# A change to a kernel

A Trainium2 kernel in raw Bass. Each change is traced through the code before it is run; then its result is given, and at the end why.

## The inputs

The reference program's inputs, by name, type and shape:

~~~text
x: float32 [4, 512, 512]
ctx_512: float32 [4, 512, 128]
mask_SxS2_bk1: bool [512, 512]
mask_BxS2_bf0: bool [4, 512]
g_xattn: float32 [1]
g_ffn: float32 [1]
L0_xattn_Wq: float32 [128, 128]
L0_xattn_bq: float32 [128]
L0_xattn_Wk: float32 [128, 128]
L0_xattn_bk: float32 [128]
L0_ffn_Wg: float32 [8, 512]
L0_ffn_W1: float32 [8, 256, 512]
L0_ffn_W2: float32 [8, 512, 256]
L0_ffn_W3: float32 [8, 256, 512]
L0_ffn_bias: float32 [8]
~~~

## The kernel

This version passes the check below. Parts that the changes do not touch are left out, as marked.

~~~python
from contextlib import ExitStack
import concourse.bass as bass
from concourse import mybir
F32 = mybir.dt.float32
F32R = mybir.dt.float32r
BF16 = mybir.dt.bfloat16
U8 = mybir.dt.uint8
I32 = mybir.dt.int32
U32 = mybir.dt.uint32
ALU = mybir.AluOpType
ACT = mybir.ActivationFunctionType
AX_X = mybir.AxisListType.X
ds = bass.ds
P = 128
EPS = 1e-5
MASKED = -1e30
LOWEST = -1e29
SCRATCH = 2048
SPARE = 2 * P
def flamingo_routed_block(nc, x, ctx_t, wqk_t, bqk, gains_bias, attn_mask, key_mask, wg_t, w13, w2, out):
    B, S, D = x.shape
    E = w13.shape[1]
    KC = D // P
    NT = S // P
    TOK = B * S
    TILES = TOK // P
    FC = w2.shape[2] // D
    F = FC * P
    W13 = KC * 2 * F
    W2 = FC * D
    REGION = TOK
    LIST = 2 * TILES + E - 1
    XR = 6
    XG = 3
    GROUPS = (7, 5, 4)
    START = (0, 7, 12)
    END = (7, 12, 16)
    MOST = max(GROUPS)
    SEGMENTS = (7, 10, LIST - 17)
    FIRST = (0, 7, 17, LIST)
    READY = (7, 12, TILES)
    UNITS = 3 * E
    PIECE = W13 // 2
    SPLITS = (1, 1, 2, 2, 1, 2, 1, 2, 1, 1, 1, 2, 1, 1, 2, 1)
    LO_BY_POOL = (0, 1, 2, 4, 6, 7, 9, 10)
    LOADS = {1: (2,), 2: (3,), 3: (4,), 5: (5,), 6: (6,), 7: (7,), 8: (8, 9), 9: (10,), 10: (11,), 11: (12, 13), 12: (14,),
             13: (15,)}
    SCATTERS = {9: (0, 0, 5), 10: (0, 5, 8), 11: (0, 8, 11), 12: (0, 11, 14)}
    SCATTERS_FIRST = 10
    LATE_SCATTERS = {0: (1, 0, 4), 1: (1, 4, 7), 2: (1, 7, 10), 5: (2, 0, 2), 6: (2, 2, 3), 7: (2, 3, 4), 8: (2, 4, 5), 9: (2, 5, 6),
                     10: (2, 6, 7), 11: (2, 7, 8)}
    SPINS = 5
    CLOSER = 24
    WARM = 7
    SLOT_SEMS = 16
    ROWS = (E - 1) * REGION + LIST * P
    RPP = ROWS // P
    assert (B, S, D, E, FC) == (4, 512, 512, 8, 2) and ROWS % P == 0
    with ExitStack() as ctx:
        def sb(name, shape, dt=F32):
            return ctx.enter_context(nc.sbuf_tensor(name, shape, dt))
        def psum(name):
            return ctx.enter_context(nc.psum_tensor(name, [P, 512], F32))
        def sem(name):
            return ctx.enter_context(nc.semaphore(name))
        ctx.enter_context(nc.allow_low_precision(reason="sums of small whole numbers"))
        xn_rows = nc.dram_tensor("xn_rows", [TOK + SPARE, D], F32)
        table = nc.dram_tensor("slot_table", [ROWS, 2], I32)
# ... lines 69 to 71 left out
        w2_hi = sb("w2_hi", [P, E * W2], F32R)
# ... lines 73 to 75 left out
        gate = rows[:, XG + 1].rearrange("p (r s) -> p r s", r=2)
        xt_hi = sb("xt_hi", [P, 2, KC, P], F32R)
        xt_lo = sb("xt_lo", [P, 2, KC, P], F32R)
        gt_hi = sb("gt_hi", [P, F], F32R)
        gt_lo = sb("gt_lo", [P, F], F32R)
        slot = sb("slot", [P, LIST, 2], I32)
        first_phase = w2_hi[:].bitcast(F32)
        def early(first, n):
            return first_phase[:, first * D:(first + n) * D]
# ... lines 85 to 96 left out
        bqk_sb = sb("bqk_sb", [P, 2])
        wg_sb = sb("wg_sb", [P, KC, E])
        gb_sb = sb("gb_sb", [P, 2 + E])
        ident = sb("ident", [P, P])
        ident_bf = sb("ident_bf", [P, P], BF16)
        earlier = sb("earlier", [P, P], BF16)
        ones = sb("ones", [P, P], BF16)
        before = sb("before", [P, E, E], BF16)
# ... lines 105 to 154 left out
        ps_s = bank[0:2]
        ps_neg, ps_t, ps_early, ps_q, ps_k, ps_l = bank[2:]
        ps_pos = (ps_early[:, 0:(MOST + 1) * E], ps_q[:, 0:(MOST + 1) * E], ps_l[:, 2 * P:2 * P + (MOST + 1) * E])
        ps_h = bank[0:2]
# ... lines 159 to 187 left out
        s_tg = sem("s_tg")
        s_qk = sem("s_qk")
        s_attn_neg = sem("s_attn_neg")
        s_exp = sem("s_exp")
        s_sq = sem("s_sq")
        s_xt = sem("s_xt")
        s_hi = sem("s_hi")
# ... lines 195 to 230 left out
        RT = 6
        WT = 11
        LS = 14
        CONSTS = 13
        EXPERTS_LISTED = (1, 4, 7)
        ROWS_LISTED = (2, 5, 8)
        LANDED_LISTED = (3, 6, 9)
        def segment(i):
            return sum(i >= first for first in FIRST[1:-1])
        def group_ending(tile):
            return END.index(tile + 1) if tile + 1 in END else None
        def units_in(step):
            done = sum(SPLITS[:step])
            return range(done, done + SPLITS[step])
        def raw(unit):
            first, n = (w13_lo, unit) if unit < 2 * E else (w2_lo, unit - 2 * E)
            return first[:, n * PIECE:(n + 1) * PIECE].bitcast(F32)
        def high(unit):
            first, n = (w13_hi, unit) if unit < 2 * E else (w2_hi, unit - 2 * E)
            return first[:, n * PIECE:(n + 1) * PIECE]
        def low(unit):
            first, n = (w13_lo, unit) if unit < 2 * E else (w2_lo, unit - 2 * E)
            return first[:, n * PIECE:(n + 1) * PIECE]
        def lo_by_dve(unit):
            return unit not in LO_BY_POOL
        def x_row(tile):
            return rows[:, (tile + 2) % XR]
        def y_row(i):
            return rows[:, XG + 2 * (i % 2)]
        def normed_row(tile):
            if tile == TILES - 1:
                return x_row(TILES - 3)
            return early(15, 1) if tile % 2 == 0 else early(13, 1)
        def normed_columns(tile):
            row = x_row(TILES - 1) if tile == TILES - 1 else early(12, 1)
            return row.rearrange("p (k s) -> p k s", k=KC)
        block = ctx.enter_context(nc.Block())
        @block.sync
        def _(sp):
            def load_ctx(b):
                if b > 0:
                    sp.wait_ge(s_proj, 2 * b)
                sp.dma_start(ctx_sb[:], ctx_t[b]).then_inc(s_ctx_in, 16)
            def load_x(tile):
                b, t = divmod(tile, NT)
                sp.dma_start(x_row(tile), x[b, t * P:(t + 1) * P, :]).then_inc(s_x_in[tile % XR], 16)
            def store_x1(tile):
                sp.wait_ge(s_x1, tile + 1)
                sp.dma_start(out[SPARE + tile * P:SPARE + (tile + 1) * P, :], x_row(tile)).then_inc(s_x1_out[tile % XR], 16)
            def store_xn(tile):
                sp.wait_ge(s_xn, tile + 1)
                sp.dma_start(xn_rows[SPARE + tile * P:SPARE + (tile + 1) * P, :], normed_row(tile)).then_inc(s_xn_out[tile % 2], 16)
            def reuse_x(tile):
                sp.wait_ge(s_x1_out[tile % XR], 16 * (tile // XR + 1))
                load_x(tile + XR)
            def load_slots(i):
                if i >= SLOT_SEMS:
                    sp.wait_ge(s_slot_in[i % SLOT_SEMS], 16 * (i // SLOT_SEMS))
                if i >= FIRST[2] + 4:
                    sp.wait_ge(s_x, i - 8)
                column = sp.value_load(list_row[0:1, i:i + 1], min_val=0, max_val=RPP - 1)
                sp.dma_start(slot[:, i:i + 1, :], by_place[:, ds(column, 1), :]).then_inc(s_slot_in[i % SLOT_SEMS], 16)
            def listed(k):
                sp.wait_ge(s_list, ROWS_LISTED[k])
                for g, n in enumerate(GROUPS):
                    if END[g] <= READY[k]:
                        sp.wait_ge(s_entry_out[g], 16 * 2 * n)
# ... lines 298 to 354 left out
            def row_done(tile):
                pool.wait_ge(s_xn, tile + 1)
                pool.wait_ge(s_x1_out[tile % XR], 16 * (tile // XR + 1))
            def normed(tile):
                col = slice(tile % NT, tile % NT + 1)
                if tile == TILES - 1:
                    row_done(TILES - 3)
                elif tile >= 2:
                    pool.wait_ge(s_xpose, tile - 1)
                    pool.wait_ge(s_xn_out[tile % 2], 16 * (tile // 2))
                pool.wait_ge(s_rstd, tile + 4)
                pool.wait_ge(s_nmean, tile + 1)
                pool.tensor_scalar(normed_row(tile), x_row(tile), nmean2[:, col], rstds[:, (tile + 3) % NT, 1:2],
                                   ALU.add, ALU.mult).then_inc(s_xn, 1)
            def split_lo(unit):
                pool.wait_ge(s_hi, unit + 1)
                pool.tensor_tensor(low(unit), raw(unit), high(unit).bitcast(F32), ALU.subtract).then_inc(s_lo_pool, 1)
            def enter_slots(g, first, last):
                pool.wait_ge(s_slots, 2 * g + 2)
                if g == 0:
                    pool.wait_ge(s_start_out, 80)
                for t, c in ((n // 2, n % 2) for n in range(first, last)):
                    pool.indirect_dma_start(
                        out=table[:, :], out_offset=bass.IndirectOffsetOnAxis(ap=slot_index[:, g % 2, t, c:c + 1], axis=0),
                        in_=entry[:, START[g] + t, c, :], in_offset=None).then_inc(s_entry_out[g], 16)
# ... lines 380 to 469 left out
        def _(act):
            def project(b):
                for i, (bank_, to) in enumerate(((ps_q, q_sb), (ps_k, k_sb))):
                    act.wait_ge(s_proj, 2 * b + i + 1)
                    if b > 0 and i == 0:
                        act.wait_ge(s_scores, b * NT)
                    act.activation(to, bank_[:], ACT.Identity, bias=bqk_sb[:, i:i + 1]).then_inc(s_qk, 1)
            def exponentials(tile):
                t = tile % NT
                act.wait_ge(s_nb, tile + 1)
                act.activation(ps_s[tile % 2][:], prob, ACT.Exp, bias=nbias[:, t:t + 1],
                               scale=rstds[:, t, 0:1], accum_out=prob_sum[:, t:t + 1]).then_inc(s_exp, 1)
            def squares(tile):
                t = tile % NT
                act.wait_ge(s_x1, tile + 1)
                act.activation(ps_s[tile % 2][:], x_row(tile), ACT.Square, bias=sum2[:, t:t + 1], scale=-float(D),
                               accum_out=sqsum2[:, t:t + 1]).then_inc(s_sq, 1)
                act.activation(nmean2[:, t:t + 1], sum2[:, t:t + 1], ACT.Copy, scale=-1.0 / D).then_inc(s_nmean, 1)
            def transposed(tile):
                act.wait_ge(s_xpose, tile + 1)
                if tile >= 1:
                    act.wait_ge(s_logits, tile)
                if tile == TILES - 1:
                    row_done(TILES - 1)
                act.copy(normed_columns(tile).rearrange("p k s -> p (k s)"), ps_t[:]).then_inc(s_xt, 1)
# ... lines 495 to 516 left out
            def router_tanh(g):
                n = GROUPS[g]
                act.wait_ge(s_logits, END[g])
                if g > 0:
                    act.wait_ge(s_wt, WT * g)
                act.activation(sig[:, 0:n].rearrange("p t e -> p (t e)"), ps_l[:, 0:n * E], ACT.Tanh,
                               scale=0.5).then_inc(s_lt, 1)
            def gathered_hi(i):
                act.wait_ge(s_x, i + 1)
                if i >= 2:
                    act.wait_ge(s_h, i - 1)
                act.copy(xt_hi[:, i % 2].rearrange("p k s -> p (k s)"), ps_x[i % 2][:]).then_inc(s_xhi, 1)
            def hidden_tanh(i):
                act.wait_ge(s_h, i + 1)
                if i >= 2:
                    act.wait_ge(s_g, i - 1)
                elif i == 0:
                    row_done(TILES - 2)
                act.activation(gate[:, i % 2, :], ps_h[i % 2][:, 0:F], ACT.Tanh, scale=0.5).then_inc(s_th, 1)
            def weighted_rows(i):
                act.wait_ge(s_o, i + 1)
                if i >= 2:
                    act.wait_ge(s_add[i % 2], 16 * (i // 2))
                else:
                    row_done(TILES - 3 + 2 * i)
                    if i == 0:
                        act.wait_ge(s_xpose, TILES)
                        act.wait_ge(s_xn_out[1], 16 * (TILES // 2))
                    else:
                        act.wait_ge(s_logits, TILES)
                act.activation(y_row(i), ps_o[i % 2][:], ACT.Copy, scale=slot[:, i, 1:2].bitcast(F32)).then_inc(s_y, 1)
            def row_done(tile):
                act.wait_ge(s_xn, tile + 1)
                act.wait_ge(s_x1_out[tile % XR], 16 * (tile // XR + 1))
            def load_weights(n):
                e = n % E
                to, of, width = (w13_lo, w13, W13) if n < E else (w2_lo, w2, W2)
                act.dma_start(to[:, e * width:(e + 1) * width].bitcast(F32), of[:, e, :]).then_inc(s_w_in[e], 16)
# ... lines 555 to 611 left out
        def _(dve):
            def first_stats(tile):
                col = slice(tile % NT, tile % NT + 1)
                dve.wait_ge(s_x_in[tile % XR], 16 * (tile // XR + 1))
                dve.bn_stats(bn1[:, tile % NT, :], x_row(tile)).then_inc(s_bn1, 1)
                dve.wait_ge(s_bn1, tile + 1)
                dve.bn_aggr(mv1[:, tile % NT, :], bn1[:, tile % NT, :]).then_inc(s_mv1, 1)
            def scores(tile):
                t = tile % NT
                dve.wait_ge(s_scores, tile + 1)
                dve.scalar_tensor_tensor(out=prob, in0=x_row(tile), scalar=mv1[:, t, 0:1],
                                         in1=ps_s[tile % 2][:], op0=ALU.subtract, op1=ALU.mult).then_inc(s_z, 1)
                dve.wait_ge(s_z, tile + 1)
                dve.wait_ge(s_neg, tile + 1)
                dve.tensor_tensor_reduce(prob, prob, ps_neg[:], 1.0, LOWEST, ALU.add,
                                         ALU.max, zmax[:, t:t + 1]).then_inc(s_zmax, 1)
            def score_bias(tile):
                t = tile % NT
                dve.wait_ge(s_zmax, tile + 1)
                dve.wait_ge(s_rstd, tile + 1)
                dve.tensor_scalar(nbias[:, t:t + 1], zmax[:, t:t + 1], rstds[:, t, 0:1], -1.0, ALU.mult,
                                  ALU.mult).then_inc(s_nb, 1)
            def residual(tile):
                t = tile % NT
                col = slice(t, t + 1)
                row = x_row(tile)
                dve.wait_ge(s_exp, tile + 1)
                dve.reciprocal(rden[:, col], prob_sum[:, col]).then_inc(s_rden, 1)
                dve.wait_ge(s_rden, tile + 1)
                dve.tensor_scalar(rgain[:, col], rden[:, col], tg[:, 0:1], None, ALU.mult).then_inc(s_rgain, 1)
                dve.wait_ge(s_rgain, tile + 1)
                dve.scalar_tensor_tensor(out=row, in0=ps_s[tile % 2][:], scalar=rgain[:, col], in1=row, op0=ALU.mult,
                                         op1=ALU.add, accum_out=sum2[:, col]).then_inc(s_x1, 1)
            def rank_step(g, step, instruction):
                instruction.then_inc(s_rt, 1)
                dve.wait_ge(s_rt, RT * g + step)
            def router_ranks(g):
                n = GROUPS[g]
                full = [P, n, E, E]
                gate_bias = gb_sb[:, 2:2 + E].unsqueeze(1).to_broadcast([P, n, E])
                other = sc[:, 0:n].unsqueeze(2).to_broadcast(full)
                own = sc[:, 0:n].unsqueeze(3).to_broadcast(full)
                above = compared[:, 0, 0:n]
                ties = compared[:, 1, 0:n]
                dve.wait_ge(s_lt, g + 1)
                if g > 0:
                    dve.wait_ge(s_slots, 2 * g)
                rank_step(g, 1, dve.tensor_scalar(sig[:, 0:n], sig[:, 0:n], 0.5, 0.5, ALU.mult, ALU.add))
                rank_step(g, 2, dve.tensor_tensor(sc[:, 0:n], sig[:, 0:n], gate_bias, ALU.add))
                dve.tensor_tensor(above, other, own, ALU.is_gt).then_inc(s_rt, 1)
                rank_step(g, 4, dve.tensor_tensor(ties, other, own, ALU.is_equal))
                rank_step(g, 5, dve.tensor_tensor(ties, ties, before[:].unsqueeze(1).to_broadcast(full), ALU.mult))
                rank_step(g, 6, dve.tensor_tensor(above, above, ties, ALU.add))
                dve.tensor_reduce(rank[:, 0:n], above, AX_X, ALU.add).then_inc(s_chosen, 1)
                dve.wait_ge(s_chosen, 3 * g + 1)
                dve.tensor_scalar(chosen[:, START[g]:END[g], :], rank[:, 0:n], 2.0, None, ALU.is_lt).then_inc(s_chosen, 1)
                if g > 0:
                    dve.wait_ge(s_pos, g)
                    dve.tensor_reduce(chosen_sum[:], chosen[:, 0:START[g], :].rearrange("p t e -> p e t"), AX_X,
                                      ALU.add).then_inc(s_chosen, 1)
                else:
                    dve.memset(chosen_sum[:], 0.0).then_inc(s_chosen, 1)
            def weight_step(g, step, instruction):
                instruction.then_inc(s_wt, 1)
                dve.wait_ge(s_wt, WT * g + step)
            def router_weights(g):
                n = GROUPS[g]
                both = [P, n, 2, E]
                weight_step(g, 1, dve.scalar_tensor_tensor(out=wts[:, 0:n], in0=rank[:, 0:n], scalar=2.0, in1=sig[:, 0:n],
                                                           op0=ALU.is_lt, op1=ALU.mult))
                weight_step(g, 2, dve.tensor_reduce(wsum[:, 0:n], wts[:, 0:n], AX_X, ALU.add))
                weight_step(g, 3, dve.reciprocal(wrec[:, 0:n], wsum[:, 0:n]))
                dve.scalar_tensor_tensor(out=wts[:, 0:n], in0=wts[:, 0:n], scalar=half_gain[:],
                                         in1=wrec[:, 0:n].unsqueeze(2).to_broadcast([P, n, E]), op0=ALU.mult,
                                         op1=ALU.mult).then_inc(s_wt, 1)
                weight_step(g, 5, dve.tensor_tensor(is_choice[:, 0:n], rank[:, 0:n].unsqueeze(2).to_broadcast(both),
                                                    choice[:].unsqueeze(1).to_broadcast(both), ALU.is_equal))
                weight_step(g, 6, dve.tensor_tensor(parts[:, 0:n], is_choice[:, 0:n],
                                                    wts[:, 0:n].unsqueeze(2).to_broadcast(both), ALU.mult))
                dve.tensor_reduce(entry[:, START[g]:END[g], :, 1].bitcast(F32), parts[:, 0:n], AX_X,
                                  ALU.add).then_inc(s_slots, 1)
            one = slice(0, 1)
            def list_step(k, step, instruction):
                instruction.then_inc(s_ls, 1)
                dve.wait_ge(s_ls, LS * k + step)
            def router_slots(g):
                n = GROUPS[g]
                last = g == len(GROUPS) - 1
                counts = ps_pos[g][one, n * E:(n + 1) * E].unsqueeze(2).to_broadcast([1, E, TILES])
                edges = tile_edge[one, 0:TILES] if last else tile_edge[one, 1:TILES + 1]
                dve.wait_ge(s_pos, g + 1)
                weight_step(g, 7, dve.tensor_tensor(slots_all[:, 0:n],
                                                    ps_pos[g][:, 0:n * E].rearrange("p (t e) -> p t e", t=n),
                                                    region_start[:].unsqueeze(1).to_broadcast([P, n, E]), ALU.add))
                if END[g] in READY:
                    list_step(READY.index(END[g]), 1,
                              dve.tensor_tensor(full_tiles[one], counts, edges.unsqueeze(1).to_broadcast([1, E, TILES]),
                                                ALU.is_gt if last else ALU.is_ge))
                dve.wait_ge(s_slots, 2 * g + 1)
                weight_step(g, 8, dve.tensor_tensor(parts[:, 0:n], is_choice[:, 0:n],
                                                    slots_all[:, 0:n].unsqueeze(2).to_broadcast([P, n, 2, E]), ALU.mult))
                if g >= 2:
                    dve.wait_ge(s_entry_out[g - 2], 16 * 2 * GROUPS[g - 2])
                weight_step(g, 9, dve.tensor_reduce(slot_of[:, 0:n], parts[:, 0:n], AX_X, ALU.add))
                weight_step(g, 10, dve.tensor_scalar(place[:, 0:n], slot_of[:, 0:n], P - 1, None, ALU.bitwise_and))
                weight_step(g, 11, dve.scalar_tensor_tensor(out=by_tile[:, 0:n], in0=place[:, 0:n], scalar=float(P * RPP - 1),
                                                            in1=slot_of[:, 0:n], op0=ALU.mult, op1=ALU.add))
                dve.tensor_scalar(slot_index[:, g % 2, 0:n], by_tile[:, 0:n], 1.0 / P, None, ALU.mult).then_inc(s_slots, 1)
            def list_tiles(k):
                n, first = SEGMENTS[k], FIRST[k]
                tiles = slice(first, first + n)
                each = [1, n, E - 1]
                list_step(k, 2, dve.tensor_reduce(n_tiles[one], full_tiles[one], AX_X, ALU.add))
                list_step(k, 3, dve.tensor_tensor(unused[one], n_tiles[one], used[one, k, :], ALU.subtract))
                list_step(k, 4, dve.tensor_tensor_scan(tiles_up_to[one], ones_row[one], unused[one], 0.0, ALU.mult, ALU.add))
                list_step(k, 5, dve.tensor_tensor(passed[one, 0:n], position[one, 0:n].unsqueeze(2).to_broadcast(each),
                                                  tiles_up_to[one, 0:E - 1].unsqueeze(1).to_broadcast(each), ALU.is_ge))
                dve.tensor_reduce(list_expert[one, tiles], passed[one, 0:n], AX_X, ALU.add).then_inc(s_list, 1)
                list_step(k, 6, dve.tensor_tensor(row_step[one], used[one, k, 1:E], n_tiles[one, 0:E - 1], ALU.subtract))
                list_step(k, 7, dve.tensor_scalar(row_step[one], row_step[one], float(REGION // P), None, ALU.add))
                dve.wait_ge(s_list, EXPERTS_LISTED[k])
                list_step(k, 8, dve.tensor_tensor(passed[one, 0:n], passed[one, 0:n],
                                                  row_step[one].unsqueeze(1).to_broadcast(each), ALU.mult))
                list_step(k, 9, dve.tensor_scalar(first_row[one, 0:n], position[one, 0:n], used[one, k, 0:1], None,
                                                  ALU.add))
                list_step(k, 10, dve.tensor_reduce(row_sum[one, 0:n], passed[one, 0:n], AX_X, ALU.add))
                dve.tensor_tensor(list_row[one, tiles], row_sum[one, 0:n], first_row[one, 0:n], ALU.add).then_inc(s_list, 1)
                begin = max(first, 1)
                behind, m = slice(begin, first + n), first + n - begin
                dve.wait_ge(s_list, ROWS_LISTED[k])
                list_step(k, 11, dve.tensor_tensor(row_sum[one, 0:m], list_expert[one, behind],
                                                   list_expert[one, begin - 1:first + n - 1], ALU.not_equal))
                dve.scalar_tensor_tensor(out=list_landed[one, behind], in0=row_sum[one, 0:m], scalar=16.0,
                                         in1=landed_base[one, begin - 1:first + n - 1], op0=ALU.mult,
                                         op1=ALU.add).then_inc(s_list, 1)
                if k + 1 < len(SEGMENTS):
                    list_step(k, 12, dve.tensor_scalar(taken[one], tiles_up_to[one], float(n), None, ALU.min))
                    list_step(k, 13, dve.tensor_tensor(used[one, k + 1, :], used[one, k, :], taken[one], ALU.add))
                    list_step(k, 14, dve.tensor_tensor(used[one, k + 1, 1:E], used[one, k + 1, 1:E], taken[one, 0:E - 1],
                                                       ALU.subtract))
            def gathered_lo(i):
                dve.wait_ge(s_xhi, i + 1)
                dve.tensor_tensor(xt_lo[:, i % 2].rearrange("p k s -> p (k s)"), ps_x[i % 2][:],
                                  xt_hi[:, i % 2].rearrange("p k s -> p (k s)").bitcast(F32),
                                  ALU.subtract).then_inc(s_xlo, 1)
            def gate_rows(i):
                dve.wait_ge(s_th, i + 1)
                dve.scalar_tensor_tensor(out=gate[:, i % 2, :], in0=gate[:, i % 2, :], scalar=1.0, in1=ps_h[i % 2][:, 0:F],
                                         op0=ALU.add, op1=ALU.mult).then_inc(s_gate, 1)
                dve.wait_ge(s_gate, i + 1)
                dve.tensor_tensor(gate[:, i % 2, :], gate[:, i % 2, :], ps_h[i % 2][:, F:2 * F], ALU.mult).then_inc(s_gated, 1)
            def gated_transposed(i):
                dve.wait_ge(s_g, i + 1)
                if i > 0:
                    dve.wait_ge(s_o, i)
                dve.tensor_copy(gt_hi[:], ps_g[:, 0:F]).then_inc(s_gt, 1)
                dve.wait_ge(s_gt, 2 * i + 1)
                dve.tensor_tensor(gt_lo[:], ps_g[:, 0:F], gt_hi[:].bitcast(F32), ALU.subtract).then_inc(s_gt, 1)
            def split_lo(unit):
                dve.wait_ge(s_hi, unit + 1)
                dve.tensor_tensor(low(unit), raw(unit), high(unit).bitcast(F32), ALU.subtract).then_inc(s_lo_dve, 1)
            dve.wait_ge(s_numbers, 1)
            dve.tensor_scalar(table_start[:, :, 0], slot_number, SPARE - 1, None,
                              ALU.bitwise_and).then_inc(s_table_start, 1)
            dve.wait_ge(s_key_in, 16)
            dve.tensor_scalar(key_neg, key_u8, MASKED, None, ALU.mult).then_inc(s_key_neg, 1)
            dve.wait_ge(s_const, CONSTS)
            dve.tensor_copy(ident_bf[:], ident[:]).then_inc(s_ident_bf, 1)
            first_stats(0)
            first_stats(1)
            first_stats(2)
            for step in range(TILES):
                scores(step)
                score_bias(step)
                if step == 1:
                    dve.tensor_scalar(half_gain[:], tg[:, 1:2], 0.5, None, ALU.mult).then_inc(s_hg, 1)
                    dve.wait_ge(s_hg, 1)
                if step > 0:
                    for unit in units_in(step - 1):
                        if lo_by_dve(unit):
                            split_lo(unit)
                if step + 3 < TILES:
                    first_stats(step + 3)
                if step == 0:
                    dve.wait_ge(s_tg, 2)
                residual(step)
                if step == END[0] + 1:
                    router_ranks(0)
                    router_weights(0)
                    router_slots(0)
                elif step == END[0] + 2:
                    list_tiles(0)
            gathered_lo(0)
            router_ranks(1)
            gathered_lo(1)
            router_weights(1)
            router_slots(1)
            for i in range(LIST):
                gate_rows(i)
                if 0 < i <= CLOSER:
                    gated_transposed(i - 1)
                if i + 2 < LIST:
                    gathered_lo(i + 2)
                if i == 0:
                    for unit in range(UNITS - 3, UNITS):
                        split_lo(unit)
                elif i == 2:
                    list_tiles(1)
                elif i == 3:
                    router_ranks(2)
                elif i == 4:
                    router_weights(2)
                    router_slots(2)
                elif i == 7:
                    list_tiles(2)
                elif i >= CLOSER:
                    gated_transposed(i)
        @block.tensor
        def _(pe):
            def project(b):
                pe.wait_ge(s_ctx_in, 16 * (b + 1))
                if b > 0:
                    pe.wait_ge(s_qk, 2 * b)
                for i, bank_ in enumerate((ps_q, ps_k)):
                    pe.matmul(bank_[:], wqk_sb[:, i * P:(i + 1) * P], ctx_sb, start=True, stop=True).then_inc(s_proj, 1)
            def scores(tile):
                b, t = divmod(tile, NT)
                pe.wait_ge(s_qk, 2 * b + 2)
                if tile >= 2:
                    pe.wait_ge(s_sq, tile - 1)
                pe.matmul(ps_s[tile % 2][:], q_sb[:, t * P:(t + 1) * P], k_sb, start=True, stop=True).then_inc(s_scores, 1)
            def masks(tile):
                b, t = divmod(tile, NT)
                if tile > 0:
                    pe.wait_ge(s_zmax, tile)
                if b == 0:
                    pe.wait_ge(s_attn_neg, t + 1)
                pe.matmul(ps_neg[:], ident_bf[:], attn_neg[:, t, :], start=True, stop=False)
                pe.matmul(ps_neg[:], ident_bf[0:B, b:b + 1].to_broadcast([B, P]), key_neg, start=False,
                          stop=True).then_inc(s_neg, 1)
            def spin(projected):
                pe.wait_ge(s_qk, 2 * projected)
                for _ in range(SPINS):
                    pe.matmul(ps_k[:], ident_bf[:], attn_neg[:, 0, :], start=True, stop=True)
            def transpose(tile):
                pe.wait_ge(s_xn, tile + 1)
                if tile >= 1:
                    pe.wait_ge(s_xt, tile)
                for k in range(KC):
                    mm = pe.transpose(ps_t[:, k * P:(k + 1) * P], normed_row(tile)[:, k * P:(k + 1) * P], ident[:])
                mm.then_inc(s_xpose, 1)
            def logits(tile):
                g = sum(tile >= end for end in END)
                t = tile - START[g]
                pe.wait_ge(s_xt, tile + 1)
                if t == 0 and g > 0:
                    pe.wait_ge(s_lt, g)
                for k in range(KC):
                    mm = pe.matmul(ps_l[:, t * E:(t + 1) * E], normed_columns(tile)[:, k, :], wg_sb[:, k, :], start=(k == 0),
                                   stop=(k == KC - 1))
                mm.then_inc(s_logits, 1)
            def positions(g):
                n, start = GROUPS[g], START[g]
                where = ps_pos[g]
                counts = where[:, n * E:(n + 1) * E]
                pe.wait_ge(s_chosen, 3 * g + 3)
                pe.wait_ge(s_slots, 2 * g)
                if g == 1:
                    pe.wait_ge(s_qk, 2 * B)
                pe.matmul(counts, ones[:], chosen_sum[:], start=True, stop=False)
                for t in range(n):
                    pe.matmul(counts, ones[:], chosen[:, start + t, :], start=False, stop=(t == n - 1))
                pe.matmul(where[:, 0:n * E], earlier[:], chosen[:, start:start + n, :].rearrange("p t e -> p (t e)"),
                          start=True, stop=False)
                for t in range(n - 1):
                    after = n - 1 - t
                    pe.matmul(where[:, (t + 1) * E:n * E].rearrange("p (t e) -> p t e", e=E), ones[:],
                              chosen[:, start + t, :].unsqueeze(1).to_broadcast([P, after, E]), start=False, stop=False)
                pe.matmul(where[:, 0:n * E].rearrange("p (t e) -> p t e", e=E), ones[:],
                          chosen_sum[:].unsqueeze(1).to_broadcast([P, n, E]), start=False,
                          stop=True).then_inc(s_pos, 1)
            def expert(i):
                if i in FIRST:
                    pe.wait_ge(s_list, EXPERTS_LISTED[segment(i)])
                return pe.value_load(list_expert[0:1, i:i + 1], min_val=0, max_val=E - 1)
            def gathered(i):
                pe.wait_ge(s_xg_in[i % XG], 16 * (i // XG + 1))
                if i >= 2:
                    pe.wait_ge(s_xlo, i - 1)
                elif i == 1:
                    pe.wait_ge(s_qk, 2 * B)
                else:
                    pe.wait_ge(s_slots, 2)
                    pe.wait_ge(s_ls, 1)
                for k in range(KC):
                    mm = pe.transpose(ps_x[i % 2][:, k * P:(k + 1) * P], xg[:, i % XG, k * P:(k + 1) * P], ident[:])
                mm.then_inc(s_x, 1)
            def hidden(i, e):
                pe.wait_ge(s_xlo, i + 1)
                if i >= 2:
                    pe.wait_ge(s_gated, i - 1)
                else:
                    pe.wait_ge(s_sq, TILES - 1 + i)
                for k in range(KC):
                    hi = w13_hi[:, ds(e * W13 + k * 2 * F, 2 * F)]
                    lo = w13_lo[:, ds(e * W13 + k * 2 * F, 2 * F)]
                    pe.matmul(ps_h[i % 2][:], xt_hi[:, i % 2, k, :], hi, start=(k == 0), stop=False)
                    pe.matmul(ps_h[i % 2][:], xt_hi[:, i % 2, k, :], lo, start=False, stop=False)
                    mm = pe.matmul(ps_h[i % 2][:], xt_lo[:, i % 2, k, :], hi, start=False, stop=(k == KC - 1))
                mm.then_inc(s_h, 1)
            def gate_transpose(i):
                pe.wait_ge(s_gated, i + 1)
                if i > 0:
                    pe.wait_ge(s_gt, 2 * i)
                for c in range(FC):
                    mm = pe.transpose(ps_g[:, c * P:(c + 1) * P], gate[:, i % 2, c * P:(c + 1) * P], ident[:])
                mm.then_inc(s_g, 1)
            def output(i, e):
                pe.wait_ge(s_gt, 2 * i + 2)
                if i >= 2:
                    pe.wait_ge(s_y, i - 1)
                elif i == 1:
                    pe.wait_ge(s_xt, TILES)
                else:
                    pe.wait_ge(s_lo_dve, sum(lo_by_dve(unit) for unit in range(UNITS)))
                    pe.wait_ge(s_slots, 4)
                for c in range(FC):
                    cols = slice(c * P, (c + 1) * P)
                    hi = w2_hi[:, ds(e * W2 + c * D, D)]
                    lo = w2_lo[:, ds(e * W2 + c * D, D)]
                    pe.matmul(ps_o[i % 2][:], gt_hi[:, cols], hi, start=(c == 0), stop=False)
                    pe.matmul(ps_o[i % 2][:], gt_hi[:, cols], lo, start=False, stop=False)
                    mm = pe.matmul(ps_o[i % 2][:], gt_lo[:, cols], hi, start=False, stop=(c == FC - 1))
                mm.then_inc(s_o, 1)
            pe.wait_ge(s_set, 1)
            zeros = zero_rows.bitcast(BF16)
            for _ in range(WARM):
                pe.matmul(ps_l[:], zeros[:, 0:P], zeros[:, 0:512], start=True, stop=True)
            pe.wait_ge(s_wqk_in, 16)
            project(0)
            pe.wait_ge(s_const, CONSTS)
            pe.wait_ge(s_ident_bf, 1)
            pe.wait_ge(s_key_neg, 1)
            scores(0)
            masks(0)
            pe.wait_ge(s_wg_in, 16)
            projected = 1
            for step in range(TILES):
                if step + 1 < TILES:
                    scores(step + 1)
                if 2 <= step <= END[0] + 2:
                    transpose(step - 2)
                if step == END[0] + 2:
                    positions(0)
                if step + 1 < TILES:
                    masks(step + 1)
                if step > END[0] + 2:
                    transpose(step - 2)
                if step == TILES - 1:
                    gathered(0)
                if step % NT == 2 and step // NT + 1 < B:
                    project(step // NT + 1)
                    projected += 1
                elif step < TILES - 1 and step != END[0] + 1:
                    spin(projected)
                if step >= 2:
                    logits(step - 2)
            gathered(1)
            pe.wait_ge(s_lo_pool, len(LO_BY_POOL))
            pe.wait_ge(s_lo_dve, sum(lo_by_dve(unit) for unit in range(2 * E)))
            experts = [expert(0)]
            for i in range(LIST):
                hidden(i, experts[i])
                if i + 1 < LIST:
                    experts.append(expert(i + 1))
                if i == 0:
                    positions(1)
                    transpose(TILES - 2)
                    gathered(2)
                    logits(TILES - 2)
                elif i == 1:
                    transpose(TILES - 1)
                    gathered(3)
                    gate_transpose(0)
                elif i < CLOSER:
                    if i == 2:
                        logits(TILES - 1)
                    output(i - 2, experts[i - 2])
                    gathered(i + 2)
                    if i == 4:
                        positions(2)
                    gate_transpose(i - 1)
                elif i == CLOSER:
                    gate_transpose(i - 1)
                    output(i - 2, experts[i - 2])
                    gathered(i + 2)
                    output(i - 1, experts[i - 1])
                    gate_transpose(i)
                else:
                    output(i - 1, experts[i - 1])
                    if i + 2 < LIST:
                        gathered(i + 2)
                    gate_transpose(i)
            output(LIST - 1, experts[LIST - 1])
def kernel(x, ctx_512, mask_SxS2_bk1, mask_BxS2_bf0, g_xattn, g_ffn, L0_xattn_Wq, L0_xattn_bq, L0_xattn_Wk,
           L0_xattn_bk, L0_ffn_Wg, L0_ffn_W1, L0_ffn_W2, L0_ffn_W3, L0_ffn_bias):
    import numpy as np
    import concourse.bacc as bacc
    from concourse.bass_utils import run_bass_kernel_spmd
    x = np.asarray(x)
    B, S, D = x.shape
    E, F, _ = L0_ffn_W1.shape
    fc, kc = F // P, D // P
    def hidden_layout(w):
        return np.asarray(w).reshape(E, F, kc, P).transpose(3, 0, 2, 1)
    w13 = np.concatenate([hidden_layout(L0_ffn_W1), hidden_layout(L0_ffn_W3)], axis=3).reshape(P, E, kc * 2 * F)
    w2 = np.asarray(L0_ffn_W2).reshape(E, D, fc, P).transpose(3, 0, 2, 1).reshape(P, E, fc * D)
    arrays = {
        "x": x,
        "ctx_t": np.asarray(ctx_512).transpose(0, 2, 1),
        "wqk_t": np.concatenate([np.asarray(L0_xattn_Wq).T, np.asarray(L0_xattn_Wk).T], axis=1),
        "bqk": np.stack([np.asarray(L0_xattn_bq), np.asarray(L0_xattn_bk)], axis=1),
        "gains_bias": np.concatenate([np.asarray(g_xattn), np.asarray(g_ffn), np.asarray(L0_ffn_bias)]),
        "attn_mask": np.asarray(mask_SxS2_bk1),
        "key_mask": np.asarray(mask_BxS2_bf0),
        "wg_t": np.asarray(L0_ffn_Wg).reshape(E, kc, P).transpose(2, 1, 0),
        "w13": w13,
        "w2": w2,
    }
    arrays = {f"in_{n}": np.ascontiguousarray(a) for n, a in arrays.items()}
    nc = bacc.Bacc("TRN2", target_bir_lowering=False, num_devices=1, dynamic_dma_scratch_size=SCRATCH)
    ins = [nc.dram_tensor(n, a.shape, mybir.dt.from_np(a.dtype), kind="ExternalInput").ap()
           for n, a in arrays.items()]
    out = nc.dram_tensor("out", (B * S + SPARE, D), F32, kind="ExternalOutput").ap()
    flamingo_routed_block(nc, *ins, out)
    r = run_bass_kernel_spmd(nc, [arrays], core_ids=[0])
    return r.results[0]["out"][SPARE:].reshape(B, S, D)
~~~

## The check

Each version is built for the chip and then run in the instruction-level simulator with its race detector on. The run must end, and the outputs must be finite and agree with the reference within bounds. A version can fail by a data race, a semaphore race, a deadlock, NaN or inf, wrong values, a read of memory that it has not written, or a refusal by the build. The simulator fills memory that was never written with NaN and refuses most reads of bytes that still belong to an earlier tile. The race detector takes semaphore waits and drains, with what follows from them, as order. Queue order serves between TensorE's matmuls and transposes, except in the row-tile case below; on another engine it does not order a compute instruction's write after an earlier compute instruction's read, whatever the distance. It also counts as data races, when nothing orders them, two engines on one PSUM bank and 32-partition quadrant, reads included; two matmuls from different row tiles of one tiling mode into one bank and quadrant; and two Pool instructions in which different Q7 cores both read or both write the same 16 partitions, the cores being counted from each operand's start partition. A wait on an engine's compute instruction covers its earlier compute instructions. Most reads of SBUF or PSUM bytes last written under another tensor's name are refused, padding included.

## Change 1, to the kernel above

~~~diff
--- before.py
+++ after.py
@@ -853,6 +853,11 @@
                 pe.wait_ge(s_qk, 2 * projected)
                 for _ in range(SPINS):
                     pe.matmul(ps_k[:], ident_bf[:], attn_neg[:, 0, :], start=True, stop=True)
+            def warm():
+                pe.wait_ge(s_qk, 2 * B)
+                for _ in range(SPINS):
+                    pe.matmul(ps_k[:].rearrange("p (a n) -> p a n", n=P), ident_bf[:],
+                              ident_bf[:].unsqueeze(1).to_broadcast([P, KC, P]), start=True, stop=True)
             def transpose(tile):
                 pe.wait_ge(s_xn, tile + 1)
                 if tile >= 1:
@@ -969,6 +974,7 @@
                     transpose(step - 2)
                 if step == TILES - 1:
                     gathered(0)
+                    warm()
                 if step % NT == 2 and step // NT + 1 < B:
                     project(step // NT + 1)
                     projected += 1
~~~

### Trace

1. The diff, hunk by hunk.
   - Hunk 1 defines `warm()` beside `spin`. It waits `s_qk >= 2 * B` = 8, then issues SPINS = 5 matmuls into `ps_k`, viewed as [128, 4, 128]. `ident_bf` is stationary, and `ident_bf` broadcast over KC = 4 is moving. No increment is added.
   - Hunk 2 calls `warm()` once, at step 15, after `gathered(0)` and before `logits(13)`.

2. Are the operands legal? The stationary operand is `ident_bf[:]`, [128, 128] bf16, as in `spin`. The moving operand has 4 × 128 = 512 columns, with a zero step in a free dimension; dim 0 still carries the partitions. The output is 512 fp32 = 2048 bytes, exactly one bank, and the Trainium skill's PSUM page allows one bank per matmul. Both views agree at [128, 4, 128]. `positions` already pairs `.rearrange("p (t e) -> p t e", e=E)` on an output with an `unsqueeze(1).to_broadcast` moving operand. The shapes fit.

3. Who writes `ident_bf` before the read? `dve.tensor_copy(ident_bf[:], ident[:]).then_inc(s_ident_bf, 1)` does, and TensorE passes `pe.wait_ge(s_ident_bf, 1)` before `scores(0)`. Could the bytes be reused by step 15? `spin` reads `attn_neg`, whose storage lines are left out; `warm` does not read it. `ident_bf` is its own `sb("ident_bf", [P, P], BF16)`, not a slice of `first_phase`, and the one printed write is that copy. Its contents remain valid.

4. Can the new wait stall? `s_qk` rises by one per ACT activation in `project`, two per batch. TensorE calls `project(0)` before the loop and `project(1..3)` at steps 2, 6 and 10. At step 11, `scores(12)` has b = 3 and waits `s_qk >= 8`. `scores(15)` at step 14 waits the same. The value is therefore already 8 when `warm` runs, and no printed line clears it. The wait closes at once and adds no cycle.

5. Do earlier readers of `ps_k` conflict? The printed reader is ACT's `act.activation(to, bank_[:], ACT.Identity, ...)` in `project`, whose increments are the ones counted. The eighth is the read of `ps_k` for batch 3, so all four reads have ended. Earlier spins and `project(3)` writes are on TensorE, with full 128-row operands. MATMULs complete in program order by the skill's TensorE page, and no row tiles are mixed. Nothing is exposed on that side.

6. Does `warm` overwrite the transposes of `gathered(0)`, just issued and soon read by ACT and DVE? The definition of `ps_x` is left out, so the waits must tell. `gathered(0)` waits `s_slots >= 2` and `s_ls >= 1`; these are the ends of DVE reads of `ps_pos[0]`, a slice of `ps_early`. `gathered(1)` instead waits `s_qk >= 8`, which guards `ps_q` or `ps_k`. `positions(1)` writes `ps_q` after only `hidden(0)`, with `s_xlo >= 1`, so rows of `gathered(1)` could not safely sit there. This fits `ps_x[0]` = `ps_early` and `ps_x[1]` = `ps_k`. `warm` then touches a bank other than the one `gathered_hi(0)` reads.

7. What about the later use of `ps_k`? `gathered(1)` follows the whole step loop on the same queue, so its transposes come after the five matmuls. Its `s_x` increment to 2 precedes `gathered_hi(1)`, which waits `s_x >= 2`; `gathered_lo(1)` follows `s_xhi >= 2`. A wait on the last transpose covers the earlier TensorE writes, so no ACT or DVE access meets a `warm` write. For i = 3, `gathered` waits `s_xlo >= 2` and is unaffected.

8. Accumulation state: each `warm` matmul is a complete group with `start=True, stop=True` and affects `has_written` only in the `ps_k` bank. No group is open there. `logits(13)` next opens groups in `ps_l`; `positions(1)` later uses `ps_q`. The values left are identity copies, finite, and replaced in all 512 columns by the KC = 4 transposes of `gathered(1)`.

9. Neighbours: at step 15, `spin` is excluded by `step < TILES - 1`, and `project` needs `step % NT == 2`, while 15 % 4 = 3. `logits(13)` keeps its own `s_xt >= 14` wait, so its inputs need nothing from `warm`.

10. Weighing: the riskiest new access is the write to `ps_k` between the two gathers. `pe.wait_ge(s_qk, 2 * B)` closes it against ACT, and program order closes it against `gathered(1)`. The residual doubt is the unseen `ps_x` line, though the printed waits agree on it. The forecast is that the version passes.

Verdict before the run: it passes the check (chance of passing: 94 in 100).

### Result

The version passed the check. It also gave the right result on a Trainium2 chip.

## Why change 1 passed

A near version failed with a data race:

~~~text
RaceCondition: Single-core race (core 0)
WRITE(w2_hi) without proper synchronization with prior op READ(w2_hi) which is PE instruction #251, but this WRITE is only synchronized with PE instructions through #246.
Prior Instruction I-3872 :  PE Matmult out=[dt.float32@bank6_set:[[512, 128], [1, 512]]] in=[dt.bfloat16@w2_hi_set+10240:[[16384, 128], [1, 512]], dt.bfloat16@ident_bf_set:[[128, 128], [1, 128]]] start_tensor_calc=True stop_tensor_calc=True tile_size=(128, 128) tile_position=(0, 0) 
Current Instruction I-2145 : ACT TensorCopy wait:S[s_w_in5]>=32 out=[dt.float32r@w2_hi_set+5120:[[8192, 128], [1, 1024]]] in=[dt.float32@w2_lo_set+5120:[[8192, 128], [1, 1024]]]  update:S[s_hi]++1
~~~

From that version to this one:

~~~diff
--- before.py
+++ after.py
@@ -854,4 +854,9 @@
                 for _ in range(SPINS):
                     pe.matmul(ps_k[:], ident_bf[:], attn_neg[:, 0, :], start=True, stop=True)
+            def warm():
+                pe.wait_ge(s_qk, 2 * B)
+                for _ in range(SPINS):
+                    pe.matmul(ps_k[:].rearrange("p (a n) -> p a n", n=P), ident_bf[:],
+                              ident_bf[:].unsqueeze(1).to_broadcast([P, KC, P]), start=True, stop=True)
             def transpose(tile):
                 pe.wait_ge(s_xn, tile + 1)
@@ -970,5 +975,5 @@
                 if step == TILES - 1:
                     gathered(0)
-                    spin(projected)
+                    warm()
                 if step % NT == 2 and step // NT + 1 < B:
                     project(step // NT + 1)
~~~

The easiest break was the choice of moving operand. The near version called `spin(projected)` after `gathered(0)`, whose matmuls read `attn_neg[:, 0, :]`. The message shows that operand as bytes of `w2_hi`, from bf16 element 10240, which is byte 20480. ACT's instruction writes `w2_hi` from fp32 element 5120, also byte 20480, for 1024 elements, and increments `s_hi`. It was ordered with PE only through #246, while the reading matmul was #251, so the write could land during the read.

`warm()` keeps the five fillers but reads `ident_bf[:].unsqueeze(1).to_broadcast([P, KC, P])`. `ident_bf` is its own tensor, written by `dve.tensor_copy(ident_bf[:], ident[:])`, and PE waits `s_ident_bf` before `scores(0)`. No weight split overwrites it. That is the line that removes the race; the ordering rule comes from the message and the check.

On the output side, `pe.wait_ge(s_qk, 2 * B)` covers ACT's reads of `ps_k`, and `gathered(1)` follows on the same queue. In the passing kernel the last `spin` is at step 14, since `step < TILES - 1` excludes step 15, so no late read of `attn_neg` exists.

The trace in hindsight. The forecast was right. Step 3 decided it: `warm` does not read `attn_neg`, whose storage is reused, and `ident_bf` stays valid. It asked the right question, but step 10 then ranked the `ps_k` write as riskiest; the near run puts the danger in the moving operand. Step 6 inferred the place of `ps_x` from waits, the definition being left out; the pass agrees with its safety but does not show the mapping. The pass, in the simulator and on the chip, settles the legality of the broadcast view in step 2 and that the wait in step 4 ends; it does not show that the wait adds no cycle, as step 4 says.

To carry over. When filler matmuls are added later in a kernel, check that each operand's bytes are not handed to another tensor by then: a discarded result still makes a read that a later write must wait for.
